# Edge-sorting stage: one engine for the hot-value products, with dead semaphores and helpers tidied

A Trainium2 kernel in raw Bass, reviewed for correctness before it was run.

## The reference

~~~python
import numpy as np
import jax
import jax.numpy as jnp
def _softmax(x, axis=-1):
    return jax.nn.softmax(x, axis=axis)
def _gelu(x):
    return jax.nn.gelu(x, approximate=True)
def _silu(x):
    return jax.nn.silu(x)
def _sigmoid(x):
    return jax.nn.sigmoid(x)
def _layernorm(x, axis=-1, eps=1e-05):
    m = jnp.mean(x, axis=axis, keepdims=True)
    v = jnp.var(x, axis=axis, keepdims=True)
    return (x - m) / jnp.sqrt(v + eps)
def _scatter_add(tgt, idx, src, axis=0):
    return tgt.at[idx].add(src)
def _segment_sum(src, seg, n):
    return jax.ops.segment_sum(src, seg, n)
kernel_name = 'mk_gnn_ffn_d1_gnn_r8_68f33d'
def setup_inputs(seed: int=0):
    np.random.seed(seed)
    _w = jnp.asarray
    def _rec_inputs():
        import jax
        import jax.numpy as jnp
        _gk = jax.random.key(seed)
        x = -0.0003713 + 1 * jax.random.normal(jax.random.fold_in(_gk, 1), (6250, 256), jnp.float32)
        _s = jax.random.randint(jax.random.fold_in(_gk, 2), (50000,), 0, 6250, jnp.int32)
        _d = jax.random.randint(jax.random.fold_in(_gk, 3), (50000,), 0, 6250, jnp.int32)
        _loop = jnp.arange(6250, dtype=jnp.int32)
        src = jnp.concatenate([_s, _d, _loop])
        dst = jnp.concatenate([_d, _s, _loop])
        _o = jnp.argsort(dst, stable=True)
        src = src[_o]
        dst = dst[_o]
        edge_weight = jax.random.uniform(jax.random.fold_in(_gk, 12), (106250,), jnp.float32, 0.0, 0.999998)
        return (x, src, dst, edge_weight)
    x, src, dst, edge_weight = _rec_inputs()
    def _L0_gnn_setup():
        import jax, jax.numpy as jnp
        import numpy as np
        N = 6250
        E = 100000
        F_IN = 256
        F_OUT = 256
        key = jax.random.key(seed)
        k1, k2, k3, k4, k5, k6 = jax.random.split(key, 6)
        x = jax.random.normal(k1, (N, F_IN), dtype=jnp.float32)
        edge_index = jax.random.randint(k2, (2, E), 0, N, dtype=jnp.int64)
        edge_values = jax.random.uniform(k3, (E,), dtype=jnp.float32)
        s_w = float(np.sqrt(6.0 / (F_IN + F_OUT)))
        s_a = float(np.sqrt(6.0 / (F_OUT + 1)))
        W = jax.random.uniform(k4, (F_IN, F_OUT), dtype=jnp.float32, minval=-s_w, maxval=s_w)
        a1 = jax.random.uniform(k5, (F_OUT, 1), dtype=jnp.float32, minval=-s_a, maxval=s_a)
        a2 = jax.random.uniform(k6, (F_OUT, 1), dtype=jnp.float32, minval=-s_a, maxval=s_a)
        return {'x': x, 'edge_index': edge_index, 'edge_values': edge_values, 'W': W, 'a1': a1, 'a2': a2}
    _L0_gnn_all = _L0_gnn_setup()
    _L0_gnn_in = {k: v for k, v in _L0_gnn_all.items() if k in ('W', 'a1', 'a2')}
    del _L0_gnn_all
    def _L0_ffn_setup():
        import jax, jax.numpy as jnp
        import numpy as np
        DIM = 256
        H = 8
        D = 64
        G = 64
        INNER = H * D
        SCALE = D ** (-0.5)
        key = jax.random.key(seed)
        ks = jax.random.split(key, 12)
        B, N = (4, 2048)
        x = jax.random.normal(ks[0], (B, N, DIM), dtype=jnp.float32)
        s = lambda fan_in: 1.0 / np.sqrt(fan_in)
        W_fx = jax.random.normal(ks[1], (DIM, INNER), dtype=jnp.float32) * s(DIM)
        b_fx = jnp.zeros((INNER,), dtype=jnp.float32)
        W_x = jax.random.normal(ks[2], (DIM, INNER), dtype=jnp.float32) * s(DIM)
        b_x = jnp.zeros((INNER,), dtype=jnp.float32)
        A = jax.random.normal(ks[3], (G, D), dtype=jnp.float32)
        Q, _ = jnp.linalg.qr(A.T)
        W_slice = Q[:, :G].astype(jnp.float32)
        b_slice = jnp.zeros((G,), dtype=jnp.float32)
        W_q = jax.random.normal(ks[4], (D, D), dtype=jnp.float32) * s(D)
        W_k = jax.random.normal(ks[5], (D, D), dtype=jnp.float32) * s(D)
        W_v = jax.random.normal(ks[6], (D, D), dtype=jnp.float32) * s(D)
        W_out = jax.random.normal(ks[7], (INNER, DIM), dtype=jnp.float32) * s(INNER)
        b_out = jnp.zeros((DIM,), dtype=jnp.float32)
        temperature = jnp.ones((1, H, 1, 1), dtype=jnp.float32) * 0.5
        return {'x': x, 'W_fx': W_fx, 'b_fx': b_fx, 'W_x': W_x, 'b_x': b_x, 'W_slice': W_slice, 'b_slice': b_slice, 'W_q': W_q, 'W_k': W_k, 'W_v': W_v, 'W_out': W_out, 'b_out': b_out, 'temperature': temperature}
    _L0_ffn_all = _L0_ffn_setup()
    _L0_ffn_in = {k: v for k, v in _L0_ffn_all.items() if k in ('W_fx', 'b_fx', 'W_x', 'b_x', 'W_slice', 'b_slice', 'W_q', 'W_k', 'W_v', 'W_out', 'b_out', 'temperature')}
    del _L0_ffn_all
    return {'x': x, 'src': src, 'dst': dst, 'edge_weight': edge_weight, 'L0_gnn_W': _L0_gnn_in['W'], 'L0_gnn_a1': _L0_gnn_in['a1'], 'L0_gnn_a2': _L0_gnn_in['a2'], 'L0_ffn_W_fx': _L0_ffn_in['W_fx'], 'L0_ffn_b_fx': _L0_ffn_in['b_fx'], 'L0_ffn_W_x': _L0_ffn_in['W_x'], 'L0_ffn_b_x': _L0_ffn_in['b_x'], 'L0_ffn_W_slice': _L0_ffn_in['W_slice'], 'L0_ffn_b_slice': _L0_ffn_in['b_slice'], 'L0_ffn_W_q': _L0_ffn_in['W_q'], 'L0_ffn_W_k': _L0_ffn_in['W_k'], 'L0_ffn_W_v': _L0_ffn_in['W_v'], 'L0_ffn_W_out': _L0_ffn_in['W_out'], 'L0_ffn_b_out': _L0_ffn_in['b_out'], 'L0_ffn_temperature': _L0_ffn_in['temperature']}
def reference(x, src, dst, edge_weight, L0_gnn_W, L0_gnn_a1, L0_gnn_a2, L0_ffn_W_fx, L0_ffn_b_fx, L0_ffn_W_x, L0_ffn_b_x, L0_ffn_W_slice, L0_ffn_b_slice, L0_ffn_W_q, L0_ffn_W_k, L0_ffn_W_v, L0_ffn_W_out, L0_ffn_b_out, L0_ffn_temperature):
    import jax
    import jax.numpy as jnp
    def _L0_gnn_ref(x, edge_index, edge_values, W, a1, a2):
        import jax, jax.numpy as jnp
        import numpy as np
        N = 6250
        E = 100000
        F_IN = 256
        F_OUT = 256
        n = x.shape[0]
        row, col = (edge_index[0], edge_index[1])
        support = x @ W
        r_D = jax.nn.sigmoid(support @ a2)
        gated = r_D * support
        msg = gated[col] * edge_values[:, None]
        out = jax.ops.segment_sum(msg, row, num_segments=n)
        sumnorm = jax.ops.segment_sum(edge_values * r_D[col, 0], row, num_segments=n)
        out = out / sumnorm[:, None]
        l_D = jax.nn.softplus(out @ a1)
        out = jnp.maximum(out, 0.0) + l_D * jnp.minimum(out, 0.0)
        out = jax.nn.elu(out)
        return out
    def _L0_ffn_ref(x, W_fx, b_fx, W_x, b_x, W_slice, b_slice, W_q, W_k, W_v, W_out, b_out, temperature):
        import jax, jax.numpy as jnp
        import numpy as np
        DIM = 256
        H = 8
        D = 64
        G = 64
        INNER = H * D
        SCALE = D ** (-0.5)
        B, N, _ = x.shape
        fx_mid = (x @ W_fx + b_fx).reshape(B, N, H, D).transpose(0, 2, 1, 3)
        x_mid = (x @ W_x + b_x).reshape(B, N, H, D).transpose(0, 2, 1, 3)
        temp = jnp.clip(temperature, 0.1, 5.0)
        slice_weights = jax.nn.softmax((x_mid @ W_slice + b_slice) / temp, axis=-1)
        slice_norm = slice_weights.sum(axis=2)
        slice_token = jnp.einsum('bhnc,bhng->bhgc', fx_mid, slice_weights)
        slice_token = slice_token / (slice_norm[..., None] + 1e-05)
        q = slice_token @ W_q
        k = slice_token @ W_k
        v = slice_token @ W_v
        attn = jax.nn.softmax(jnp.einsum('bhgc,bhkc->bhgk', q, k) * SCALE, axis=-1)
        out_slice = jnp.einsum('bhgk,bhkc->bhgc', attn, v)
        out_x = jnp.einsum('bhgc,bhng->bhnc', out_slice, slice_weights)
        out_x = out_x.transpose(0, 2, 1, 3).reshape(B, N, INNER)
        return out_x @ W_out + b_out
    edge_index = jnp.stack([src, dst])
    x = x + _L0_gnn_ref(_layernorm(x, axis=-1), edge_index, edge_weight, L0_gnn_W, L0_gnn_a1, L0_gnn_a2)
    x = x + _L0_ffn_ref(_layernorm(x, axis=-1)[None], L0_ffn_W_fx, L0_ffn_b_fx, L0_ffn_W_x, L0_ffn_b_x, L0_ffn_W_slice, L0_ffn_b_slice, L0_ffn_W_q, L0_ffn_W_k, L0_ffn_W_v, L0_ffn_W_out, L0_ffn_b_out, L0_ffn_temperature)[0]
    return x
_drawn_inputs = setup_inputs
def setup_inputs(seed=0):
    import zlib
    import numpy as np
    out = dict(_drawn_inputs(seed))
    spreads = {'L0_ffn_b_fx': (0.0, 0.1),
     'L0_ffn_b_x': (0.0, 0.8),
     'L0_ffn_b_slice': (0.0, 2.0),
     'L0_ffn_b_out': (0.0, 0.1),
     'L0_ffn_temperature': (0.5, 0.6)}
    factors = {'L0_ffn_W_x': 8.0, 'L0_ffn_W_slice': 8.0, 'L0_ffn_W_q': 8.0, 'L0_ffn_W_k': 8.0}
    for name, (base, spread) in spreads.items():
        noise = np.random.default_rng([zlib.crc32(name.encode()), seed]).standard_normal(out[name].shape)
        drawn = base * np.exp(spread * noise) if base else spread * noise
        out[name] = jnp.asarray(drawn.astype(out[name].dtype))
    for name, factor in factors.items():
        out[name] = (out[name] * factor).astype(out[name].dtype)
    return out
~~~

## The kernel before

This version passed the check below.

Parts that the change does not touch are left out, as marked.

~~~python
import numpy as np
from contextlib import ExitStack
import concourse.bass as bass
from concourse import mybir
F32 = mybir.dt.float32
BF16 = mybir.dt.bfloat16
I32 = mybir.dt.int32
U8 = mybir.dt.uint8
ALU = mybir.AluOpType
ACT = mybir.ActivationFunctionType
AX = mybir.AxisListType
P = 128
N = 6250
F = 256
E = 106250
NB = -(-N // P)
TAIL = N - (NB - 1) * P
ECOL = E // P
EREST = E - ECOL * P
EC = 832
TQ = 18
TS = TQ - 1
T = NB * TQ
OV = -(-(E // P + NB) // 2) * 2
PB = TQ * P + P
LL = NB * PB + OV * P + (EC - ECOL) * P
GC = 32
HC = GC // 2
RUN = 80
HA = 2
HP = HC - HA
NG = EC // GC
HS = HC + 1
VB = 2 * NB
G0 = 2
assert NG % 2 == 0 and (NG - G0) * 2 == NB - 1
UG = (5, 10, 15, TQ)
BF = 5
AH = 9
H = 8
G = 64
D = 64
HG = H * G
NP2 = H // 2
GW = F + 1
U = 8
Q = 7
assert NB % Q == 0
EPS = 1e-5
SCALE = float(D) ** -0.5
ds = bass.ds
class Chain:
    def __init__(self, eng, sem):
        self.eng, self.sem, self.n, self.loop, self.per = eng, sem, 0, 0, 0
    def __call__(self, ins):
        ins.then_inc(self.sem, 1)
        self.n += 1
        self.eng.wait_ge(self.sem, self.loop + self.n)
        return self
    def enter(self, i, first, per):
        self.loop = (i - first) * per
# ... lines 62 to 64 left out
def build(nc, x, src, dst, ew, W, a1, a2, W_fx, b_fx, W_x, b_x, W_slice, b_slice, W_q, W_k, W_v,
          W_out, b_out, temp, out, gtab, srt, ovs):
    with ExitStack() as ctx:
        def sb(name, shape, dt=F32):
            return ctx.enter_context(nc.sbuf_tensor(name, shape, dt))
        def sem(name):
            return ctx.enter_context(nc.semaphore(name))
        bank = [ctx.enter_context(nc.psum_tensor(f"bank{i}", [P, 512], F32)) for i in range(8)]
# ... lines 73 to 77 left out
        RW = max(TQ * GW, 4736)
        SW = max(TQ * P, 2308)
# ... lines 80 to 82 left out
        S = S_t[:, 0:TQ * P].rearrange("p (u r) -> p u r", r=P)
        class Carve:
            def __init__(self, t, at, end):
                self.t, self.at, self.end = t, at, end
            def __call__(self, n, dt=F32):
                v = self.t[:, self.at:self.at + n]
                self.at += n
                assert self.at <= self.end
                return v if dt == F32 else v.bitcast(dt)
        carve = Carve(big, NB * GW, 4 * NB * P)
        rowi = carve(EC, I32)
        coli = carve(EC, I32)
        ewf = carve(EC)
        packf = carve(EC)
        hif = carve(EC)
        hib = carve(EC // 2, BF16)
        rankf = carve(EC)
        slotf = carve(EC)
        scan = carve(EC)
        sloti = carve(EC, I32)
        tmpi = carve(EC, I32)
        zeros = carve(LL // P)
        cnt, ntf, ctf, base = carve(NB), carve(NB), carve(NB), carve(NB)
# ... lines 106 to 112 left out
        carve = Carve(rows_t, 0, RW)
        mask = carve(EC // 4, U8)
        onesb = carve(EC // 2, BF16)
        lower = carve(P)
        lowerb = carve(P // 2, BF16)
        iotab = carve(P // 2, BF16)
        iota1 = carve(P)
        carve = Carve(big, 0, NB * GW)
        hot_s = [carve(HC * RUN).rearrange("p (j s) -> p j s", s=RUN) for k in range(2)]
        hot_v = [carve(HC * VB).rearrange("p (j v b) -> p j v b", v=2, b=NB) for k in range(2)]
        def halved(t, j=HS):
            return t.rearrange("p (b h j) -> p b h j", h=2, j=j)
        flags = [carve(NB * HS, BF16) for k in range(2)]
        flags4 = [halved(t) for t in flags]
        reset = carve(NB * HS, BF16)
        run = carve(NB * HS, BF16)
        run4 = halved(run)
        buckets = halved(carve(NB * HC, BF16), HC)
        prod = carve(NB * HC, BF16)
        cntp = [carve(2 * NB, BF16).rearrange("p (h v b) -> p h v b", h=2, v=2) for k in range(2)]
        runs = [carve(2 * RUN)[0:VB, :] for k in range(2)]
# ... lines 134 to 171 left out
        padf = sb("padf", [P, 1])
        zcol = sb("zcol", [P, 1])
        a1b = sb("a1b", [P, F])
        Wxs = sb("Wxs", [P, 2, HG])
        bxs = sb("bxs", [1, HG])
        zrow = sb("zrow", [1, P])
        Ws2 = sb("Ws2", [P, P])
        tb = sb("tb", [P, H])
# ... lines 180 to 185 left out
        neededi = sb("neededi", [1, 2, NB], I32)
        idx = sb("idx", [VB, 2, 2], I32)
        ctcol = sb("ctcol", [NB, 1])
        part = sb("part", [P, Q])
        sm = sb("sm", [P, 2, 4])
        hm = sb("hm", [P, 3, H])
        RI, ZD, ZA, EX, LG, LD, VA, LV, RS, NW, NM = range(11)
# ... lines 193 to 195 left out
        def col(n):
            return bc[:, n:n + 1]
        ring_s = sb("ring_s", [P, 2, U], I32)
        ring_r = sb("ring_r", [P, 2, U])
# ... lines 200 to 211 left out
        def pairs(t, n=P):
            return t.rearrange("p (c n) -> p c n", n=n)
        MnT = S_t[:, 0:2 * HG].rearrange("p (k n) -> p k n", k=2)
        Mn = S_t[:, 2 * HG:4 * HG].rearrange("p (c f) -> p c f", f=F)
# ... lines 216 to 239 left out
        s_slot = sem("s_slot")
        s_stage = sem("s_stage")
        s_scat = [sem(f"s_scat{k}") for k in range(2)]
        s_pack = sem("s_pack")
        s_flag = sem("s_flag")
        s_base = sem("s_base")
        s_bs = sem("s_bs")
        s_cp = sem("s_cp")
        s_tot = sem("s_tot")
        s_idx0 = sem("s_idx0")
        s_g1 = sem("s_g1")
        s_gr = sem("s_gr")
        s_prod = sem("s_prod")
        s_hs = sem("s_hs")
        s_hv = sem("s_hv")
        s_hva = sem("s_hva")
        s_put = sem("s_put")
        s_out = sem("s_out")
        s_run = sem("s_run")
        s_long = sem("s_long")
        s_longt = sem("s_longt")
        s_need = sem("s_need")
        s_slow = sem("s_slow")
        s_gen = sem("s_gen")
        s_srec0 = sem("s_srec0")
        s_srec1 = sem("s_srec1")
        s_free = sem("s_free")
        s_ti = sem("s_ti")
        s_ge = sem("s_ge")
        s_gs = sem("s_gs")
        s_nov = sem("s_nov")
# ... lines 271 to 293 left out
        s_gt = sem("s_gt")
        s_gd = [sem(f"s_gd{k}") for k in range(2)]
        s_idx = sem("s_idx")
        s_row = [sem(f"s_row{u}") for u in range(TQ)]
        s_S = sem("s_S")
        s_seg = sem("s_seg")
        s_rel = sem("s_rel")
        s_ex = sem("s_ex")
        s_x1 = sem("s_x1")
        s_w3z = sem("s_w3z")
        s_w3 = sem("s_w3")
        s_z1 = sem("s_z1")
        s_l1 = sem("s_l1")
        s_l2 = sem("s_l2")
        s_zs = sem("s_zs")
        s_mz = sem("s_mz")
        s_lm = sem("s_lm")
        s_ls = sem("s_ls")
        s_le = sem("s_le")
        s_sw = sem("s_sw")
        s_wt = sem("s_wt")
        s_wc = sem("s_wc")
        s_M = sem("s_M")
        s_mid = sem("s_mid")
        s_mic = sem("s_mic")
        s_mn = sem("s_mn")
        s_ma = sem("s_ma")
        s_mia = sem("s_mia")
        s_wl = sem("s_wl")
        s_o = sem("s_o")
        s_os = sem("s_os")
# ... lines 325 to 337 left out
        late += [(bfx, b_fx.rearrange("(o n) -> o n", o=1)), (bob, b_out.partition_broadcast(G))]
        for i, w in enumerate((W_q, W_k, W_v)):
            late += [(W3[k * G:(k + 1) * G, i, k * G:(k + 1) * G], w) for k in range(2)]
        LAST = NB - 1
        block = ctx.enter_context(nc.Block())
        @block.sync
        def _(sp):
            sp.wait_ge(s_clear, 1)
            for t, a in ((rowi, src), (coli, dst), (ewf, ew)):
                sp.dma_start(t[:, 0:ECOL], a[0:P * ECOL].rearrange("(p j) -> p j", p=P)).then_inc(s_edge, 16)
                sp.dma_start(t[0:EREST, ECOL:ECOL + 1],
                             a[P * ECOL:E].rearrange("(p j) -> p j", j=1)).then_inc(s_edge, 16)
            sp.wait_ge(s_clear, 3)
            sp.wait_ge(s_zero, 1)
# ... lines 352 to 368 left out
            with sp.If_ne(slow, 0):
                for k in range(2):
                    sp.dma_start(srt[k * LL:(k + 1) * LL, :].rearrange("(p t) o -> p (t o)", p=P), zeros).then_inc(s_zdma, 16)
                for k in range(2):
                    sp.wait_ge(s_scat[k], 32 * EC // 2)
            def lists(lo, hi, sem):
                for k in range(2):
                    d = srec[:, k, lo * TQ:hi * TQ].rearrange("p (b t) -> p b t", t=TQ)
                    a = srt[k * LL + lo * PB:k * LL + hi * PB, :].rearrange("(b q) o -> b (q o)", q=PB)
                    sp.dma_start(d[:, :, 0:TS], a[:, 0:TS * P].rearrange("b (p t) -> p b t", t=TS)).then_inc(sem, 16)
                    sp.dma_start(d[:, :, TS:TQ], a[:, TS * P:TQ * P].rearrange("b (p t) -> p b t", t=1),
# ... lines 380 to 421 left out
        def _(pool):
            pool.iota(iota[:, :], pattern=[[1, P]], base=0, channel_multiplier=0,
                      allow_small_or_imprecise_dtypes=True).then_inc(s_const, 1)
            pool.iota(iotap[:, :], pattern=[[1, 1]], base=0, channel_multiplier=1,
                      allow_small_or_imprecise_dtypes=True).then_inc(s_const, 1)
            pool.iota(slotf[:, ECOL:EC], pattern=[[P, EC - ECOL]], base=NB * PB + OV * P, channel_multiplier=1,
                      allow_small_or_imprecise_dtypes=True).then_inc(s_const, 1)
            pool.iota(firstc[0:VB, :], pattern=[[1, 1]], base=0, channel_multiplier=PB,
                      allow_small_or_imprecise_dtypes=True).then_inc(s_const, 1)
            pool.memset(ones[:, :], 1.0).then_inc(s_const, 1)
            pool.memset(onesb[:, :], 1.0).then_inc(s_const, 1)
            pool.memset(ovr[:, :, :], 0.0).then_inc(s_const, 1)
            pool.memset(rows[:, TS, :], 0.0).then_inc(s_const, 1)
            def values(g, k, h):
                pool.wait_ge(s_flag, g + 1)
                if not (isinstance(g, int) and g == 0):
                    pool.wait_ge(s_put, g * 2 + h - 1)
                for i, t in enumerate((packf, ewf)):
                    m = pool.tensor_tensor(hot_v[h][:, 0:HP, i, :],
                                           flags4[k][:, :, h, 1:1 + HP].rearrange("p b j -> p j b"),
                                           t[:, ds(g * GC + h * HC, HP)].unsqueeze(2).broadcast_to([P, HP, NB]), ALU.mult)
                m.then_inc(s_hv, 1)
            def send(g, k, h):
                if isinstance(g, int) and g == 0 and h == 0:
                    pool.wait_ge(s_zdma, 32)
                else:
                    pool.wait_ge(s_run, g * 32 + h * 16)
                pool.wait_ge(s_idx0, g + (1 + h))
                pool.wait_ge(s_out, g + 1)
                pool.sem_inc(s_tick, 1)
                pool.indirect_dma_start(
                    srt[:, :], bass.IndirectOffsetOnAxis(ap=idx[:, k, h:h + 1], axis=0),
                    runs[k][:, h * RUN:(h + 1) * RUN], None).then_inc(s_run, 16)
            def both(g, k, first=False):
                values(g, k, 0)
                if not first:
                    send(g - 2, k, 1)
                values(g, k, 1)
                send(g - 1, 1 - k, 0)
            pool.wait_ge(s_pack, 1)
            values(0, 0, 0)
            values(0, 0, 1)
            both(1, 1, True)
            with pool.Fori(1, NG // 2) as i:
# ... lines 466 to 472 left out
            def scatter(i, k, start=False):
                for n, t in enumerate((packf, ewf)):
                    if n == 1 or not start:
                        pool.wait_ge(s_scat[k], i * 32 * U + n * 16 * U)
# ... lines 477 to 488 left out
            with pool.If_ne(slow, 0):
                pool.wait_ge(s_zdma, 64)
                pool.wait_ge(s_slot, 1)
                for k in range(2):
                    scatter(0, k, True)
                with pool.Fori(1, EC // (2 * U)) as i:
                    for k in range(2):
                        scatter(i, k)
# ... lines 497 to 511 left out
            def gather(b, k, start=False):
                pool.wait_ge(s_idx, b + 1)
                needed = pool.to_reg(pool.value_load(neededi[0:1, 0, ds(b, 1)], min_val=0, max_val=1))
                def tile(u):
                    pool.indirect_dma_start(
                        rows[:, u, :], None, gtab[:, :],
                        bass.IndirectOffsetOnAxis(ap=ring_i[:, k, u:u + 1], axis=0)).then_inc(s_row[u], 16)
                for lo, hi in zip((0,) + UG, UG):
                    if not start:
                        pool.wait_ge(s_seg, b * TQ - TQ + hi)
                        pool.sem_inc(s_tick, 1)
                    for u in range(lo, min(hi, TS)):
                        tile(u)
                with pool.If_ne(needed, 0):
# ... lines 526 to 533 left out
        def _(dve):
            step = Chain(dve, s_dve)
            v = nc.vector
            v.memset(rowi[:, ECOL:EC], NB * P)
            v.memset(coli[:, ECOL:EC], 0)
            v.memset(ewf[:, ECOL:EC], 0.0).then_inc(s_clear, 1)
            v.memset(zeros, 0.0).then_inc(s_clear, 1)
            v.memset(res[:, LAST, :], 0.0).then_inc(s_clear, 1)
            v.memset(zcol[:, :], 0.0)
            v.memset(Ws2[:, :], 0.0).then_inc(s_zero, 1)
            v.memset(zrow[:, :], 0.0).then_inc(s_zs, 1)
            v.memset(reset, 1.0)
            step(v.memset(oneb, 1.0))
            v.memset(halved(reset)[:, :, :, 0:1], 0.0)
            dve.wait_ge(s_const, 8)
# ... lines 549 to 551 left out
            step(v.tensor_copy(iotab, iota[:, :]))
            v.tensor_copy(buckets.rearrange("p b h j -> p b (h j)"), iotab[:, 0:NB].unsqueeze(2).broadcast_to([P, NB, GC]))
            v.tensor_scalar(iota1, iota[:, :], 1.0, None, ALU.add)
            v.memset(valid[:, :], 1.0)
            step(v.tensor_scalar(over[0:VB, :], iotap[0:VB, :], float(NB), float(LL - NB * PB), ALU.is_ge, ALU.mult))
            step(v.tensor_tensor(firstc[0:VB, :], firstc[0:VB, :], over[0:VB, :], ALU.add))
            v.tensor_copy(idx[:, 0, 0:1], firstc[0:VB, :]).then_inc(s_idx0, 1)
            step(v.tensor_scalar(padf[:, :], iotap[:, :], float(TAIL), None, ALU.is_ge))
            step(v.tensor_scalar(valid[:, LAST:NB], padf[:, :], -1.0, 1.0, ALU.mult, ALU.add))
            dve.wait_ge(s_edge, 96)
            step(v.tensor_scalar(sloti, rowi, 7, None, ALU.logical_shift_right))
            step(v.tensor_scalar(tmpi, rowi, P - 1, None, ALU.bitwise_and))
            step(v.tensor_copy(hif, sloti))
            step(v.tensor_copy(hib, sloti))
            step(v.scalar_tensor_tensor(tmpi, coli, 7, tmpi, ALU.logical_shift_left, ALU.bitwise_or))
            v.tensor_copy(packf, tmpi).then_inc(s_pack, 1)
            def flag(g, k):
                if not (isinstance(g, int) and g < 2):
                    dve.wait_ge(s_hv, g * 2 - 2)
                    dve.wait_ge(s_hva, g * 2 - 2)
                v.tensor_tensor(flags4[k][:, :, :, 1:HS],
                                hib[:, ds(g * GC, GC)].rearrange("p (h j) -> p h j", h=2).unsqueeze(1)
                                .broadcast_to([P, NB, 2, HC]),
                                buckets, ALU.is_equal).then_inc(s_flag, 1)
            def rank(g, k, ahead=None, i=None):
                start = isinstance(g, int) and g == 0
                dve.wait_ge(s_bs, g + 1)
                step(v.tensor_tensor_scan(run, reset, flags[k], 0.0, ALU.mult, ALU.add))
                if not (isinstance(g, int) and g < 2):
                    dve.wait_ge(s_tot, g)
                for h in range(2):
                    m = v.tensor_tensor(cntp[k][:, h, :, :],
                                        run4[:, :, h, HC:HS].rearrange("p b o -> p o b").broadcast_to([P, 2, NB]),
                                        flags4[k][:, :, h, 0:1].rearrange("p b o -> p o b").broadcast_to([P, 2, NB]),
                                        ALU.subtract)
                m.then_inc(s_cp, 1)
                v.tensor_tensor(halved(prod, HC), run4[:, :, :, 1:HS], flags4[k][:, :, :, 1:HS], ALU.mult).then_inc(s_prod, 1)
                if ahead is not None:
                    flag(ahead, 1 - k)
                if i is not None:
                    place(g - 1, 1 - k)
                dve.wait_ge(s_prod, g + 1)
                step(v.tensor_reduce(rankf[:, ds(g * GC, GC)], prod.rearrange("p (b j) -> p j b", j=GC), AX.X, ALU.add))
                for h in range(2):
                    if not start:
                        dve.wait_ge(s_put, g * 2 + h - 1)
                    v.tensor_tensor(hot_s[h],
                                    rankf[:, ds(g * GC + h * HC, HC)].unsqueeze(2).broadcast_to([P, HC, RUN]),
                                    iota1[:, 0:RUN].unsqueeze(1).broadcast_to([P, HC, RUN]), ALU.is_equal).then_inc(s_hs, 1)
                    if i is not None:
                        gates(i, h, isinstance(i, int) and i == 0)
            def place(g, k):
                dve.wait_ge(s_tot, g + 1)
                if not (isinstance(g, int) and g == 0):
                    dve.wait_ge(s_run, g * 32 - 16)
                v.tensor_scalar(idx[:, k, 1:2], bank[2][0:VB, 1:2], float(TQ * P), firstc[0:VB, :], ALU.min, ALU.add)
                v.tensor_scalar(idx[:, 1 - k, 0:1], bank[2][0:VB, 0:1], float(TQ * P), firstc[0:VB, :],
                                ALU.min, ALU.add).then_inc(s_idx0, 1)
            flag(0, 0)
# ... lines 611 to 619 left out
            dve.wait_ge(s_wxs, 1)
            tbc = tb[:, :].unsqueeze(2)
            for k in range(2):
                v.tensor_tensor(Wxs[:, k, :].rearrange("p (h g) -> p h g", g=G),
                                bank[4 + k][:, :].rearrange("p (h g) -> p h g", g=G),
                                tbc.broadcast_to([P, H, G]), ALU.mult)
            step(v.tensor_tensor(bxs[:, :].rearrange("p (h g) -> p h g", g=G),
                                 bank[3][0:1, :].rearrange("p (h g) -> p h g", g=G),
                                 bsr[:, :].unsqueeze(1).broadcast_to([1, H, G]), ALU.add))
            v.tensor_tensor(bxs[:, :].rearrange("p (h g) -> p h g", g=G),
                            bxs[:, :].rearrange("p (h g) -> p h g", g=G),
                            tb[0:1, :].unsqueeze(2).broadcast_to([1, H, G]), ALU.mult).then_inc(s_wxd, 1)
            def stats(b, view):
                return v.bn_stats(st6[:, ds(b, 1), :].rearrange("p o s -> p (o s)"), view)
            def norm_stats():
                v.tensor_tensor(mean[:, :], st6[:, :, 1], st6[:, :, 4], ALU.add)
# ... lines 636 to 661 left out
            def gates(i, h, first):
                if h == 0:
                    dve.wait_ge(s_gx, i * 2 + 2)
                    v.tensor_scalar(sm[:, :, 1:2], sm[:, :, 0:1], 1.0, None, ALU.add).then_inc(s_g1, 1)
                    return
                if not first:
                    for k in range(2):
                        dve.wait_ge(s_gd[k], i * 16)
                dve.wait_ge(s_g1, i + 1)
                v.reciprocal(Gt[:, :, F:GW], sm[:, :, 1:2]).then_inc(s_gr, 2)
            def both(g, k, i, last=False):
                if i is None:
                    place(g - 1, 1 - k)
# ... lines 675 to 781 left out
            def decode(b, k):
# ... lines 783 to 787 left out
                dve.wait_ge(s_idx, b + 1)
            def select(b, k, lo, hi, start=False):
                for u in range(lo, hi):
                    if not start:
# ... lines 792 to 794 left out
            def feat(b):
                return res[:, ds(b, 1), :].rearrange("p o f -> p (o f)")
            def take(b, k, last):
                dve.wait_ge(s_seg, b * TQ + TQ)
                dve.wait_ge(s_ov[k], (b - k) * 8 + 16)
# ... lines 800 to 828 left out
            def softmax(b, start=False):
                dve.wait_ge(s_lm, b + 1)
                step(v.tensor_reduce(hm[:, 0, :], heads(bank[4][:, :]), AX.X, ALU.max))
                v.tensor_tensor(heads(lg[:, :]), heads(bank[4][:, :]),
                                hm[:, 0, :].unsqueeze(2).broadcast_to([P, H, G]), ALU.subtract).then_inc(s_ls, 1)
                dve.wait_ge(s_le, b + 1)
                step(v.tensor_reduce(hm[:, 1, :], heads(lg[:, :]), AX.X, ALU.add))
# ... lines 836 to 838 left out
                v.tensor_tensor(heads(sw[:, :]), heads(lg[:, :]),
                                hm[:, 2, :].unsqueeze(2).broadcast_to([P, H, G]), ALU.mult).then_inc(s_sw, 1)
            def main(b, k, left, start=False):
                if left >= 1:
# ... lines 843 to 886 left out
            v.tensor_copy(nbT, bank[6][0:1, :]).then_inc(s_mic, 1)
            def halves(dst, psum, last=None):
                w = psum.rearrange("p (c n) -> p c n", n=P)
                v.tensor_copy(dst[0:G, :, 0:G], w[0:G, :, 0:G])
                return v.tensor_copy(dst[G:P, :, G:P], w[G:P, :, G:P])
            waitmid()
            halves(tokd, bank[7][:, :])
# ... lines 894 to 900 left out
            step(v.tensor_reduce(nrm[:, 0, :], sc, AX.X, ALU.max))
            v.tensor_tensor(al[:, :, :], sc, nrm[:, 0, :].unsqueeze(2).broadcast_to([P, NP2, G]),
                            ALU.subtract).then_inc(s_mic, 1)
            dve.wait_ge(s_mia, 1)
            step(v.tensor_reduce(nrm[:, 1, :], al[:, :, :], AX.X, ALU.add))
            step(v.reciprocal(nrm[:, 2, :], nrm[:, 1, :]))
            for lo in (0, G):
                m = v.tensor_tensor(ad[lo:lo + G, :, lo:lo + G], al[lo:lo + G, :, :],
                                    nrm[lo:lo + G, 2, :].unsqueeze(2).broadcast_to([G, NP2, G]), ALU.mult)
            m.then_inc(s_mic, 1)
            waitmid()
# ... lines 912 to 929 left out
        def _(act):
            a = nc.scalar
            a.preload_act_table_set("natural_log_exp_and_others")
            step = Chain(act, s_act)
            def guess(n, d, t, v):
                act.wait_ge(s_var, n)
                step(a.activation(t, v, ACT.Ln))
                a.activation(d, t, ACT.Exp, scale=-0.5).then_inc(s_rs0, 1)
            def front(g, k):
                act.wait_ge(s_base, g + 1)
                if not (isinstance(g, int) and g < 2):
                    act.wait_ge(s_cp, g - 1)
                a.copy(flags4[k][:, :, :, 0], bank[0][:, 0:2 * NB].rearrange("p (b h) -> p b h", h=2)).then_inc(s_bs, 1)
            def runs_out(g, k):
                act.wait_ge(s_put, g * 2 + 2)
                if not (isinstance(g, int) and g < 2):
                    act.wait_ge(s_run, g * 32 - 32)
                a.copy(runs[k], bank[1 + 4 * k][0:VB, 0:2 * RUN]).then_inc(s_out, 1)
            def values(g, k):
                act.wait_ge(s_flag, g + 1)
                for h in range(2):
                    if not (isinstance(g, int) and g == 0):
                        act.wait_ge(s_put, g * 2 + h - 1)
                    for j in range(HP, HC):
                        for i, t in enumerate((packf, ewf)):
                            m = a.activation(hot_v[h][:, j, i, :], flags4[k][:, :, h, 1 + j], ACT.Identity, bias=zcol[:, 0:1],
                                             scale=t[:, ds(g * GC + (h * HC + j), 1)])
                    m.then_inc(s_hva, 1)
            def xnorm(b, k, first):
                if not first:
                    act.wait_ge(s_xt, b - 1)
                a.activation(xn1[:, k, :], res[:, ds(b, 1), :].rearrange("p o f -> p (o f)"), ACT.Identity,
                             bias=nmr[:, ds(b, 1)], scale=rstd[:, ds(b, 1)]).then_inc(s_xn, 1)
            def xtrans(b, k, first):
                act.wait_ge(s_xt, b + 1)
                if not first:
                    act.wait_ge(s_gm, b - 1)
                a.copy(xT1[:, k, :], bank[6 + k][:, 0:F]).then_inc(s_xc, 1)
            def gate(b, k, first):
                act.wait_ge(s_gm, b + 1)
                if not first:
                    act.wait_ge(s_gr, b - 1)
                a.activation(sm[:, k, 0:1], bank[3 + k][:, F:GW], ACT.Exp, scale=-1.0).then_inc(s_gx, 1)
            def gated(b, k):
                act.wait_ge(s_gr, b + 1)
                a.activation(Gt[:, k, 0:F], bank[3 + k][:, 0:F], ACT.Identity, bias=zcol[:, 0:1],
                             scale=Gt[:, k, F:GW]).then_inc(s_gt, 1)
            def both(g, k, i, last=False):
                first = isinstance(i, int) and i == 0
                if not first:
                    for j in range(2):
                        gate(i * 2 - 2 + j, j, isinstance(i, int) and i == 1)
                for j in range(2):
                    xnorm(i * 2 + j, j, first)
                if not last:
                    front(g + 1, 1 - k)
                runs_out(g - 1, 1 - k)
                for j in range(2):
                    xtrans(i * 2 + j, j, first)
                for j in range(2):
                    if not first:
                        gated(i * 2 - 2 + j, j)
                if not last:
                    values(g + 1, 1 - k)
            front(0, 0)
            values(0, 0)
            front(1, 1)
            for k in range(2):
                act.wait_ge(s_wxt, k + 1)
                a.copy(WxT[:, :, k * P:(k + 1) * P], bank[6 + k][:, :].rearrange("p (c n) -> p c n", n=P)).then_inc(s_wxc, 1)
            values(1, 1)
            runs_out(0, 0)
            front(2, 0)
            guess(1, rstd[:, :], lnv[:, :], nwt[:, :])
            act.wait_ge(s_rs, 1)
            values(2, 0)
            both(G0, 0, 0)
            both(G0 + 1, 1, 1)
            with act.Fori(1, (NG - G0) // 2 - 1) as i:
                for k in range(2):
                    both(i * 2 + (G0 + k), k, i * 2 + k)
            both(NG - 2, 0, NG - 2 - G0)
            both(NG - 1, 1, NG - 1 - G0, True)
            for j in range(2):
                gate(NB - 3 + j, j, False)
            runs_out(NG - 1, 1)
            xnorm(LAST, 0, False)
            for j in range(2):
                gated(NB - 3 + j, j)
            xtrans(LAST, 0, False)
            gate(LAST, 0, False)
            gated(LAST, 0)
            def main(b, start=False):
                act.wait_ge(s_z1, b + 1)
                a.activation(col(EX), col(ZA), ACT.Exp).then_inc(s_l1, 1)
                act.wait_ge(s_l1, b * 2 + 1)
                a.activation(col(LG), col(EX), ACT.Ln, bias=1.0).then_inc(s_l1, 1)
                if not start:
                    act.wait_ge(s_x1, b)
                a.activation(pos[:, :], ag[:, 0:F], ACT.Relu, scale=col(RI)).then_inc(s_rel, 1)
                act.wait_ge(s_l2, b + 1)
                a.activation(neg[:, :], neg[:, :], ACT.Exp, scale=col(LD)).then_inc(s_ex, 1)
                step.n = 1
                step.loop = b
                guess(b + 2, col(RS), col(LV), col(VA))
                act.wait_ge(s_rs, b + 2)
                if not start:
                    act.wait_ge(s_M, b)
                a.activation(xn[:, :], res[:, ds(b, 1), :].rearrange("p o f -> p (o f)"), ACT.Identity,
                             bias=col(NM), scale=col(RS)).then_inc(s_xn, 1)
                if not start:
                    keep(b - 1)
# ... lines 1042 to 1057 left out
            for c in range(2, NP2):
                m = a.activation(Mn[:, c, :], bank[3][:, (c % 2) * F:(c % 2 + 1) * F], ACT.Identity, bias=zcol[:, 0:1],
                                 scale=nrm[:, 1, c:c + 1])
            m.then_inc(s_ma, 1)
            act.wait_ge(s_mid, 1)
# ... lines 1063 to 1068 left out
            act.wait_ge(s_mic, 5)
            a.activation(al[:, :, :], al[:, :, :], ACT.Exp, scale=SCALE).then_inc(s_mia, 1)
            act.wait_ge(s_mid, 7)
            a.copy(Pm[:, 2:4, :], bank[7][:, :].rearrange("p (c f) -> p c f", f=F)).then_inc(s_ma, 1)
# ... lines 1073 to 1080 left out
                    load(i * 2 + k, k, False)
            load(LAST, 0, False)
        @block.tensor
        def _(pe):
            def mm(o, l, r, start=True, stop=True):
                return nc.tensor.matmul(o, l, r, start=start, stop=stop, skip_group_check=True)
            def above(g, k):
                pe.wait_ge(s_flag, g + 1)
                if not (isinstance(g, int) and g == 0):
                    pe.wait_ge(s_bs, g)
                for j in range(HC):
                    m = mm(bank[0][:, 0:VB], lowerb, flags4[k][:, :, :, 1 + j], j == 0, j == HC - 1)
                m.then_inc(s_base, 1)
            def put(g, k, h):
                pe.wait_ge(s_hv, g * 2 + h + 1)
                pe.wait_ge(s_hva, g * 2 + h + 1)
                pe.wait_ge(s_hs, g * 2 + h + 1)
                if h == 0 and not (isinstance(g, int) and g < 2):
                    pe.wait_ge(s_out, g - 1)
                for j in range(HC):
                    m = mm(bank[1 + 4 * k][0:VB, h * RUN:(h + 1) * RUN], hot_v[h][:, j, :, :].rearrange("p v b -> p (v b)"),
                           hot_s[h][:, j, :], j == 0, j == HC - 1)
                m.then_inc(s_put, 1)
            def later(k):
                mm(bank[2][0:VB, 1:2], cntp[k][:, 1, :, :].rearrange("p v b -> p (v b)"), oneb[:, 1:2], False, False)
            def total(g, k):
                pe.wait_ge(s_cp, g + 1)
                if not (isinstance(g, int) and g == 0):
                    pe.wait_ge(s_idx0, g + 1)
                    later(1 - k)
                first = isinstance(g, int) and g == 0
                def add(lo, hi, k, h, start=False):
                    return mm(bank[2][0:VB, lo:hi], cntp[k][:, h, :, :].rearrange("p v b -> p (v b)"),
                              oneb[:, lo:hi], start, False)
                add(0, 2, k, 0, first)
                add(0, 1, k, 1).then_inc(s_tot, 1)
            def transposes(n, src, ps):
                pe.wait_ge(s_xn, n + 1)
                for c in range(2):
                    t = nc.tensor.transpose(ps[:, c * P:(c + 1) * P], src[:, c * P:(c + 1) * P], ident[:, :])
                t.then_inc(s_xt, 1)
            def xtrans(b, k, first):
                if not first:
                    pe.wait_ge(s_xc, b - 1)
                transposes(b, xn1[:, k, :], bank[6 + k])
            def support(b, k, first):
                pe.wait_ge(s_xc, b + 1)
                if not first:
                    pe.wait_ge(s_gt, b - 1)
                mm(bank[3 + k][:, 0:GW], xT1[:, k, 0:P], Wg[:, 0, :], True, False)
                mm(bank[3 + k][:, 0:GW], xT1[:, k, P:F], Wg[:, 1, :], False, True).then_inc(s_gm, 1)
            def both(g, k, i, last=False):
                first = isinstance(i, int) and i == 0
                if not last:
                    above(g + 1, 1 - k)
                for j in range(2):
# ... lines 1137 to 1187 left out
                    w = OV // 2
                    m = mm(bank[1 + c][0:1, 0:w], ones[0:NB, 0:1], ge[0:NB, c * w:(c + 1) * w])
                m.then_inc(s_gs, 1)
                pe.wait_ge(s_off, 1)
                with pe.Fori(0, nov) as t:
                    pe.wait_ge(s_orow, t * 16 + 16)
                    pe.wait_ge(s_oS, t * 4 + 4)
                    pe.wait_ge(s_oadd, t + 1)
                    mm(bank[0][:, 0:GW], oS, orow).then_inc(s_oseg, 1)
            pe.wait_ge(s_zs, 1)
            pe.wait_ge(s_need, 1)
            pe.wait_ge(s_gt, NB)
            pe.wait_ge(s_wxd, 1)
            pe.wait_ge(s_ovd, 1)
            for c in (2, 3, 5):
                m = mm(bank[c][:, :], zrow[0:1, 0:P], bxs[:, :], True, False)
            m.then_inc(s_mz, 1)
            def segment(b, k, lo, hi, start=False):
                for u in range(lo, hi):
                    if u < TS:
                        pe.wait_ge(s_row[u], b * 16 + 16)
                    else:
                        pe.wait_ge(s_row[u], pe.value_load(neededi[0:1, 1, ds(b, 1)], min_val=16, max_val=16 * NB))
                    pe.wait_ge(s_S, b * TQ + u + 1)
                    if u == 0 and not start:
                        pe.wait_ge(s_ev, b - 1)
                    mm(bank[k][:, 0:GW], S[:, u, :], rows[:, u, :], u == 0, u == TQ - 1).then_inc(s_seg, 1)
            def logits(b, start=False):
                if not start:
                    pe.wait_ge(s_ls, b)
                mm(bank[4][:, :], ones[0:1, :], bxs[:, :], True, False)
                pe.wait_ge(s_xc, b + NB + 1)
                mm(bank[4][:, :], xT[:, 0:P], Wxs[:, 0, :], False, False)
# ... lines 1221 to 1314 left out
_INS = ['x', 'src', 'dst', 'edge_weight', 'L0_gnn_W', 'L0_gnn_a1', 'L0_gnn_a2', 'L0_ffn_W_fx', 'L0_ffn_b_fx',
        'L0_ffn_W_x', 'L0_ffn_b_x', 'L0_ffn_W_slice', 'L0_ffn_b_slice', 'L0_ffn_W_q', 'L0_ffn_W_k', 'L0_ffn_W_v',
        'L0_ffn_W_out', 'L0_ffn_b_out', 'L0_ffn_temperature']
def kernel(**inputs):
# ... lines 1319 to 1324 left out
    for name in _INS:
        a = _np.ascontiguousarray(inputs[name])
        arrays[f"in_{name}_dram"] = a
        args.append(nc.dram_tensor(f"in_{name}_dram", a.shape, _mybir.dt.from_np(a.dtype), kind="ExternalInput").ap())
    out = nc.dram_tensor("out_0_dram", (N, F), F32, kind="ExternalOutput").ap()
    gtab = nc.dram_tensor("gated_rows_dram", (NB * P, GW), F32, kind="Internal").ap()
    srt = nc.dram_tensor("sorted_edges_dram", (2 * LL, 1), F32, kind="Internal").ap()
    ovs = nc.dram_tensor("overflow_sums_dram", (P, NB, GW), F32, kind="Internal").ap()
# ... lines 1333 to 1336 left out
~~~

## The change

The sort places each edge's packed index and weight by multiplying one-hot bucket flags with `packf` and `ewf`, then contracting with rank one-hots on the tensor engine. Two of every sixteen columns of `hot_v` were produced on the scalar engine; now Pool produces all sixteen, and the semaphore `s_hva` goes away with the scalar engine's `values`. The change also derives `EC` from `ECOL`, folds `later` into a shared `add`, and drops `s_mz`.

~~~diff
--- before.py
+++ after.py
@@ -16,9 +16,9 @@
 NB = -(-N // P)
 TAIL = N - (NB - 1) * P
 ECOL = E // P
 EREST = E - ECOL * P
-EC = 832
+EC = -(-(ECOL + 1) // 32) * 32
 TQ = 18
 TS = TQ - 1
 T = NB * TQ
 OV = -(-(E // P + NB) // 2) * 2
@@ -26,10 +26,8 @@
 LL = NB * PB + OV * P + (EC - ECOL) * P
 GC = 32
 HC = GC // 2
 RUN = 80
-HA = 2
-HP = HC - HA
 NG = EC // GC
 HS = HC + 1
 VB = 2 * NB
 G0 = 2
@@ -251,9 +249,8 @@
         s_gr = sem("s_gr")
         s_prod = sem("s_prod")
         s_hs = sem("s_hs")
         s_hv = sem("s_hv")
-        s_hva = sem("s_hva")
         s_put = sem("s_put")
         s_out = sem("s_out")
         s_run = sem("s_run")
         s_long = sem("s_long")
@@ -305,9 +302,8 @@
         s_z1 = sem("s_z1")
         s_l1 = sem("s_l1")
         s_l2 = sem("s_l2")
         s_zs = sem("s_zs")
-        s_mz = sem("s_mz")
         s_lm = sem("s_lm")
         s_ls = sem("s_ls")
         s_le = sem("s_le")
         s_sw = sem("s_sw")
@@ -436,11 +432,11 @@
                 pool.wait_ge(s_flag, g + 1)
                 if not (isinstance(g, int) and g == 0):
                     pool.wait_ge(s_put, g * 2 + h - 1)
                 for i, t in enumerate((packf, ewf)):
-                    m = pool.tensor_tensor(hot_v[h][:, 0:HP, i, :],
-                                           flags4[k][:, :, h, 1:1 + HP].rearrange("p b j -> p j b"),
-                                           t[:, ds(g * GC + h * HC, HP)].unsqueeze(2).broadcast_to([P, HP, NB]), ALU.mult)
+                    m = pool.tensor_tensor(hot_v[h][:, :, i, :],
+                                           flags4[k][:, :, h, 1:HS].rearrange("p b j -> p j b"),
+                                           t[:, ds(g * GC + h * HC, HC)].unsqueeze(2).broadcast_to([P, HC, NB]), ALU.mult)
                 m.then_inc(s_hv, 1)
             def send(g, k, h):
                 if isinstance(g, int) and g == 0 and h == 0:
                     pool.wait_ge(s_zdma, 32)
@@ -567,9 +563,8 @@
             v.tensor_copy(packf, tmpi).then_inc(s_pack, 1)
             def flag(g, k):
                 if not (isinstance(g, int) and g < 2):
                     dve.wait_ge(s_hv, g * 2 - 2)
-                    dve.wait_ge(s_hva, g * 2 - 2)
                 v.tensor_tensor(flags4[k][:, :, :, 1:HS],
                                 hib[:, ds(g * GC, GC)].rearrange("p (h j) -> p h j", h=2).unsqueeze(1)
                                 .broadcast_to([P, NB, 2, HC]),
                                 buckets, ALU.is_equal).then_inc(s_flag, 1)
@@ -944,18 +939,8 @@
                 act.wait_ge(s_put, g * 2 + 2)
                 if not (isinstance(g, int) and g < 2):
                     act.wait_ge(s_run, g * 32 - 32)
                 a.copy(runs[k], bank[1 + 4 * k][0:VB, 0:2 * RUN]).then_inc(s_out, 1)
-            def values(g, k):
-                act.wait_ge(s_flag, g + 1)
-                for h in range(2):
-                    if not (isinstance(g, int) and g == 0):
-                        act.wait_ge(s_put, g * 2 + h - 1)
-                    for j in range(HP, HC):
-                        for i, t in enumerate((packf, ewf)):
-                            m = a.activation(hot_v[h][:, j, i, :], flags4[k][:, :, h, 1 + j], ACT.Identity, bias=zcol[:, 0:1],
-                                             scale=t[:, ds(g * GC + (h * HC + j), 1)])
-                    m.then_inc(s_hva, 1)
             def xnorm(b, k, first):
                 if not first:
                     act.wait_ge(s_xt, b - 1)
                 a.activation(xn1[:, k, :], res[:, ds(b, 1), :].rearrange("p o f -> p (o f)"), ACT.Identity,
@@ -988,22 +973,17 @@
                     xtrans(i * 2 + j, j, first)
                 for j in range(2):
                     if not first:
                         gated(i * 2 - 2 + j, j)
-                if not last:
-                    values(g + 1, 1 - k)
             front(0, 0)
-            values(0, 0)
             front(1, 1)
             for k in range(2):
                 act.wait_ge(s_wxt, k + 1)
                 a.copy(WxT[:, :, k * P:(k + 1) * P], bank[6 + k][:, :].rearrange("p (c n) -> p c n", n=P)).then_inc(s_wxc, 1)
-            values(1, 1)
             runs_out(0, 0)
             front(2, 0)
             guess(1, rstd[:, :], lnv[:, :], nwt[:, :])
             act.wait_ge(s_rs, 1)
-            values(2, 0)
             both(G0, 0, 0)
             both(G0 + 1, 1, 1)
             with act.Fori(1, (NG - G0) // 2 - 1) as i:
                 for k in range(2):
@@ -1092,28 +1072,24 @@
                     m = mm(bank[0][:, 0:VB], lowerb, flags4[k][:, :, :, 1 + j], j == 0, j == HC - 1)
                 m.then_inc(s_base, 1)
             def put(g, k, h):
                 pe.wait_ge(s_hv, g * 2 + h + 1)
-                pe.wait_ge(s_hva, g * 2 + h + 1)
                 pe.wait_ge(s_hs, g * 2 + h + 1)
                 if h == 0 and not (isinstance(g, int) and g < 2):
                     pe.wait_ge(s_out, g - 1)
                 for j in range(HC):
                     m = mm(bank[1 + 4 * k][0:VB, h * RUN:(h + 1) * RUN], hot_v[h][:, j, :, :].rearrange("p v b -> p (v b)"),
                            hot_s[h][:, j, :], j == 0, j == HC - 1)
                 m.then_inc(s_put, 1)
-            def later(k):
-                mm(bank[2][0:VB, 1:2], cntp[k][:, 1, :, :].rearrange("p v b -> p (v b)"), oneb[:, 1:2], False, False)
+            def add(lo, hi, k, h, start=False):
+                return mm(bank[2][0:VB, lo:hi], cntp[k][:, h, :, :].rearrange("p v b -> p (v b)"),
+                          oneb[:, lo:hi], start, False)
             def total(g, k):
                 pe.wait_ge(s_cp, g + 1)
                 if not (isinstance(g, int) and g == 0):
                     pe.wait_ge(s_idx0, g + 1)
-                    later(1 - k)
-                first = isinstance(g, int) and g == 0
-                def add(lo, hi, k, h, start=False):
-                    return mm(bank[2][0:VB, lo:hi], cntp[k][:, h, :, :].rearrange("p v b -> p (v b)"),
-                              oneb[:, lo:hi], start, False)
-                add(0, 2, k, 0, first)
+                    add(1, 2, 1 - k, 1)
+                add(0, 2, k, 0, isinstance(g, int) and g == 0)
                 add(0, 1, k, 1).then_inc(s_tot, 1)
             def transposes(n, src, ps):
                 pe.wait_ge(s_xn, n + 1)
                 for c in range(2):
@@ -1199,10 +1175,9 @@
             pe.wait_ge(s_gt, NB)
             pe.wait_ge(s_wxd, 1)
             pe.wait_ge(s_ovd, 1)
             for c in (2, 3, 5):
-                m = mm(bank[c][:, :], zrow[0:1, 0:P], bxs[:, :], True, False)
-            m.then_inc(s_mz, 1)
+                mm(bank[c][:, :], zrow[0:1, 0:P], bxs[:, :], True, False)
             def segment(b, k, lo, hi, start=False):
                 for u in range(lo, hi):
                     if u < TS:
                         pe.wait_ge(s_row[u], b * 16 + 16)
~~~

## The check

The check is the build for the chip, then a run in the instruction-level simulator with its race detector on. The run must end, and the outputs must be finite and agree with the reference within bounds. The ways it can end:

A. it passes
B. a data race: two accesses to the same memory (SBUF, PSUM or DRAM) that nothing orders, a PSUM bank conflict among them
C. a semaphore race: a wait that different increments can meet, or an increment or clear that is not ordered with a wait and can change what the wait sees
D. deadlock or hang: instructions wait on each other for ever, whether the build finds the cycle, the simulator stops, or the run times out
E. NaN or inf turns up in an output or on the way
F. wrong values: finite, but they differ from the reference by more than the check allows
G. a read of memory that was never written or still holds another tile's data, or an access out of bounds
H. the build refuses the kernel: no space, an operand or instruction that the hardware rules do not allow, or a check of the builder such as low-precision accumulation
I. the chip stops the program with an error

## The review, before the run

**Ordering lost with `s_hva` (highest risk).** It ordered ACT's work before DVE's `flag` and PE's `put`, and ACT's own waits on `s_flag` and `s_put` go with it. Each dependency needs another carrier.

- `hot_v[h]`, read after write: Pool now writes all of `[:, :, i, :]`. `put` waits `s_hv >= g*2+h+1`, and Pool increments once per half after both products.
- `hot_v[h]`, write after read: Pool waits `s_put >= g*2+h-1`. The put of (g-1, h) is number 2(g-1)+h+1 = 2g+h-1, so the count is exact.
- `flags4[k][..., 1:HS]`, rewritten by `flag(g)`: Pool's last read for g-2 gives `s_hv` = 2g-2, which DVE waits for. PE's `above(g-2)` is covered because `rank(g-2)` waited `s_bs >= g-1`, and `front(g-2)` had waited `s_base >= g-1`.
- `flags4[k][..., 0]`, written by `front(g)`: its readers are DVE's scan and `cntp` subtraction of g-2, covered by `s_cp >= g-1`. Pool's wider slice `1:HS` still excludes column 0.
- ACT's lost `s_flag` wait is implied: `front(g)` waits `s_base`, and `above` waits `s_flag`.
- Of `gate`, `xnorm` and the next `front`, ACT's lost `s_put` wait lets only the first two `xnorm` calls run before `put`; `gate` and `front` wait for `s_gm` and `s_base` increments that PE makes after that `put`. They touch `sm`, `xn1`, flag column 0 and banks 3, 4 and 0, none of which `put` uses.
- `zcol` was first used in ACT's `values`. Its first use now is `gated`, behind `s_gr`, a much later DVE increment than the memset.

**PSUM banks.**
- Bank 0: `s_base` and `s_bs` alternate.
- Banks 1 and 5: `runs_out` waits `s_put >= 2g+2`, and `put(g, h=0)` waits `s_out >= g-1`.
- Bank 5 also holds the early `Wxs` product that DVE reads. `put(1)` waits `s_hs >= 3`. DVE should run `rank(1)` below the `Wxs` code, so that increment follows the read. `s_hva` for group 1 never carried this order.
- Bank 2: `total(g)` waits `s_idx0 >= g+1`, which is one initial increment plus g calls of `place`.
- Banks 3 and 4: `support` waits `s_gt >= b-1`. The first write is behind `s_xc`, hence `s_rs`, after DVE's `Wxs` reads.
- Banks 6 and 7: `s_xc >= b-1`. The first use follows ACT's `WxT` copies through `s_xn`.
- Zero matmuls on banks 2, 3 and 5: `s_gt >= NB` puts them after the final `runs_out` and `gated`; `s_need`, `s_wxd` and `s_ovd` remain.

**Counts and deadlock.** `s_hv` still rises 2 per group, 52 over 26 groups. No wait was added on ACT, DVE or PE, Pool gains none, and no visible line still waits for the removed increments of `s_hva` and `s_mz`, so no new cycle can form. `runs_out` still waits `s_run >= 32g-32`, exactly the sends of g-2. The Pool engine runs longer, which only delays others.

**Constants.** ECOL = 830 and EREST = 10, so EC = ceil(831/32)*32 = 832, as before. NG = 26, NB = 49, and (26-2)*2 = 48 satisfies the assert.

**`later` to `add`.** `add(1, 2, 1 - k, 1)` expands to the same bank slice, the same `cntp[1-k][:, 1]`, the same `oneb[:, 1:2]` and the same flags. The first start flag still applies only to g == 0.

**Shapes and numerics.** All three Pool operands become [128, 16, 49] with the same access-pattern rank. The flag is 0 or 1, so the product equals ACT's scaled Identity exactly. `packf` stays below 2^24. The padding of `ewf` and `packf` is initialised, and `s_pack` covers it because DVE had waited `s_edge >= 96`. By the Trainium skill's GPSIMD page, Pool cannot touch PSUM; every operand here is SBUF.

**Least trust.** The removed names `s_mz`, `s_hva`, `HP` and `later` could still be used in code not shown, which would stop the build. No visible line waits on `s_mz`, and its matmuls are followed by matmuls on the same engine. A final `later` is not needed, because bank 2 column 0 already holds both halves after the last `total`. An alias among unseen carved buffers is the other remainder.

Chances: A 93%, B 3%, C 0.5%, D 1%, E 0.3%, F 0.7%, G 0.5%, H 0.9%, I 0.1%.

Forecast: A.

## The result

The version passed the check.

## Which parts matter

Each of these was run through the same check:

- the change without its part at lines 255 to 309 (from `s_hva = sem("s_hva")`) of the kernel before: passed the check

## Why

The change removes one producer of `hot_v` and its semaphore. It holds because every order that `s_hva` gave either lost its subject or is carried by another wait.

**`hot_v`, write before read.** Pool now writes `hot_v[h][:, :, i, :]`, all sixteen columns, and `m.then_inc(s_hv, 1)` sits on the second product of each half. `put` waits `pe.wait_ge(s_hv, g * 2 + h + 1)`, which is the count after groups 0 to g-1 and half h of group g. Had the scalar engine's part gone while Pool kept `0:HP`, columns 14 and 15 would have no visible writer, yet `for j in range(HC)` in `put` reads them. Not run.

**`hot_v`, read before rewrite.** Pool waits `s_put >= g * 2 + h - 1`. The put of group g-1, half h, is increment 2(g-1)+h+1, the same number. One less would let Pool overwrite a half that PE may still be reading. Not run.

**`flags4[k]`.** Its readers are Pool, PE and DVE.
- `flag(g)` waits `s_hv >= 2g-2`, which covers Pool through group g-2.
- PE's `above(g-2)` is ordered through `s_base`, then `front(g-2)` on the scalar engine, then `s_bs`, which `rank(g-2)` waits for.
- The scalar engine now only writes column 0, after `s_cp >= g-1`.
- Pool's slice `1:HS` is exactly the sixteen flag columns. A slice `0:HC` would have taken in the carry column and dropped the last edge. Not run.

**Semaphore removal on both sides.** The waits on `s_hva` were dropped in both `flag` and `put`. Leaving the one in `put`, with the declaration kept, would have made PE wait for a first increment that no engine issues any more, since the scalar engine's `values` was the only visible source. Not run.

**`total` and bank 2.** `add(1, 2, 1 - k, 1)` expands to the old `later(1 - k)`: bank 2 column 1, `cntp[1 - k][:, 1]`, `oneb[:, 1:2]`, both flags false. Only group 0 passes `start` as true, so no later `total` clears the running total. `cntp[k]` is safe to reuse: half 1 of group g-2 is last read in `total(g-1)`, whose final matmul brings `s_tot` to g, and `rank(g)` waits `s_tot >= g`. Passing `k` in place of `1 - k` would have added the wrong group's counts. Not run.

**Constants.** ECOL is 830, so `EC` is 26 times 32, or 832, as before. All sizes derived from it are unchanged.

**Numbers.** The product of a 0 or 1 flag with a value is that value or zero on either engine. `packf` is below 2^24.

**What the runs settle.** The full change passes, so no left-out line still needs `s_hva`, `s_mz`, `HP` or `later`. The change without the part at lines 255 to 309, which takes out two semaphore declarations, also passes, so keeping or dropping those declarations does not decide the result. The other parts were not run separately. Aliases among buffers carved in left-out lines are vouched for only by the runs.

## On a chip

The pass does not settle timing on a chip: by the Trainium skill's SBUF page, a Vector instruction with two SBUF inputs and a Pool instruction that reads SBUF contend for the shared port, and the one that starts second waits for the first to end. Pool's longer products can meet the flag and rank work there, which costs time; the order still rests on the semaphores. No run on a chip is shown.

## The review in hindsight

The review was right, and the deciding step was to list each dependency that `s_hva` carried and name its new carrier. The step "Pool's last read for g-2 gives `s_hv` = 2g-2, which DVE waits for" closes Pool's side of the reuse of `flags4`. The step "`put` waits `s_hv >= g*2+h+1`" closes the read of `hot_v`.

Its stated doubt, that removed names "could still be used in code not shown", was settled by the full change building and passing.

One gap remains. The review compared `later` with `add` argument by argument but did not write out the reuse of `cntp`, the operand of both. The line that closes it was visible: `dve.wait_ge(s_tot, g)` in `rank`. The order of `put(1)` after the `Wxs` reads on bank 5 was inferred from where DVE runs `rank(1)`, and the review worded it as an inference.

## What to carry to other kernels

When work moves from one engine to another and a semaphore goes away, list every read and write that the semaphore ordered, and find for each the count on another semaphore that now orders it. Check that the remaining producer covers the whole index range its consumer reads, and that the increments and all their waits leave together. When a helper is folded into a more general one, expand the call by hand and compare slice, buffer parity and accumulation flags.
